# Moving the low-half subtractions of the gate/up, LoRA and down weights from GpSimd to the Vector engine

A Trainium2 kernel in raw Bass, reviewed for correctness before it was run.

## The reference

~~~python
import numpy as np
import jax
import jax.numpy as jnp
def _softmax(x, axis=-1):
    return jax.nn.softmax(x, axis=axis)
def _gelu(x):
    return jax.nn.gelu(x, approximate=True)
def _silu(x):
    return jax.nn.silu(x)
def _sigmoid(x):
    return jax.nn.sigmoid(x)
def _layernorm(x, axis=-1, eps=1e-05):
    m = jnp.mean(x, axis=axis, keepdims=True)
    v = jnp.var(x, axis=axis, keepdims=True)
    return (x - m) / jnp.sqrt(v + eps)
def _scatter_add(tgt, idx, src, axis=0):
    return tgt.at[idx].add(src)
def _segment_sum(src, seg, n):
    return jax.ops.segment_sum(src, seg, n)
kernel_name = 'mk_adaln_ffn_d2_seqx_r8_170805'
def setup_inputs(seed: int=0):
    np.random.seed(seed)
    _w = jnp.asarray
    def _rec_inputs():
        import jax
        import jax.numpy as jnp
        _rk = jax.random.key(seed)
        x = -0.000125 + 0.9999 * jax.random.normal(jax.random.fold_in(_rk, 1), (64, 32, 512), jnp.float32)
        _lenS = 32 - jax.random.randint(jax.random.fold_in(_rk, 7), (64,), 0, max(1, 32 // 4) + 1, jnp.int32)
        _lenS2 = 32 - jax.random.randint(jax.random.fold_in(_rk, 8), (64,), 0, max(1, 32 // 4) + 1, jnp.int32)
        itok_B_3_7 = jax.random.randint(jax.random.fold_in(_rk, 11), (64,), 3, 8, jnp.int32)
        itok_B_2_6 = jax.random.randint(jax.random.fold_in(_rk, 12), (64,), 2, 7, jnp.int32)
        return (x, itok_B_3_7, itok_B_2_6)
    x, itok_B_3_7, itok_B_2_6 = _rec_inputs()
    def _L0_cond_setup():
        import jax, jax.numpy as jnp
        import numpy as np
        MAX_LORAS, OUT, IN = (8, 512, 512)
        B, S = (4, 256)
        key = jax.random.key(seed)
        k1, k2, k3 = jax.random.split(key, 3)
        x = jax.random.normal(k1, (B, S, IN), dtype=jnp.float32)
        weight = jax.random.normal(k2, (MAX_LORAS, OUT, IN), dtype=jnp.float32) * 0.02
        adapter_ids = jax.random.randint(k3, (B,), 0, MAX_LORAS, dtype=jnp.int32)
        return {'x': x, 'weight': weight, 'adapter_ids': adapter_ids}
    _L0_cond_all = _L0_cond_setup()
    _L0_cond_in = {k: v for k, v in _L0_cond_all.items() if k in ('weight',)}
    del _L0_cond_all
    def _L0_ffn_setup():
        import jax, jax.numpy as jnp
        import numpy as np
        B, T, D_IN, D_OUT = (8, 256, 512, 512)
        N_LORAS, RANK = (16, 32)
        SCALING = 1.0
        key = jax.random.key(seed)
        ks = jax.random.split(key, 8)
        std = 1.0 / D_IN ** 0.5
        x = jax.random.normal(ks[0], (B, T, D_IN), dtype=jnp.float32)
        idx = jax.random.randint(ks[1], (B,), 0, N_LORAS)
        gate = jax.nn.one_hot(idx, N_LORAS, dtype=jnp.float32)
        kernel = jax.random.normal(ks[2], (D_IN, D_OUT), dtype=jnp.float32) * std
        bias = jnp.zeros((D_OUT,), dtype=jnp.float32)
        lora_A = jax.random.normal(ks[3], (N_LORAS, RANK, D_IN), dtype=jnp.float32) * std
        lora_B = jax.random.normal(ks[4], (N_LORAS, D_OUT, RANK), dtype=jnp.float32) * 0.01
        lora_A_shared = jax.random.normal(ks[5], (RANK, D_IN), dtype=jnp.float32) * std
        lora_B_shared = jax.random.normal(ks[6], (D_OUT, RANK), dtype=jnp.float32) * 0.01
        return {'x': x, 'gate': gate, 'kernel': kernel, 'bias': bias, 'lora_A': lora_A, 'lora_B': lora_B, 'lora_A_shared': lora_A_shared, 'lora_B_shared': lora_B_shared}
    _L0_ffn_all = _L0_ffn_setup()
    _L0_ffn_in = {k: v for k, v in _L0_ffn_all.items() if k in ('gate', 'kernel', 'bias', 'lora_A', 'lora_B', 'lora_A_shared', 'lora_B_shared')}
    del _L0_ffn_all
    def _L1_cond_setup():
        import jax, jax.numpy as jnp
        import numpy as np
        B, N, H, F = (4, 64, 512, 1376)
        L, R, RANK = (1, 16, 16)
        SCALE = 0.5
        key = jax.random.key(seed)
        ks = jax.random.split(key, 12)
        nrm = lambda k, shape, fan: jax.random.normal(k, shape, jnp.float32) * fan ** (-0.5)
        inp = {'x': jax.random.normal(ks[0], (B, N, H), jnp.float32), 'W_gate': nrm(ks[1], (F, H), H), 'W_up': nrm(ks[2], (F, H), H), 'W_down': nrm(ks[3], (H, F), F), 'A_gate': nrm(ks[4], (L, R, RANK, H), H), 'B_gate': nrm(ks[5], (L, R, F, RANK), RANK), 'A_up': nrm(ks[6], (L, R, RANK, H), H), 'B_up': nrm(ks[7], (L, R, F, RANK), RANK), 'A_down': nrm(ks[8], (L, R, RANK, F), F), 'B_down': nrm(ks[9], (L, R, H, RANK), RANK), 'lora_indices': jax.random.randint(ks[10], (B,), 0, R), 'layer_idx': 0}
        return inp
    _L1_cond_all = _L1_cond_setup()
    _L1_cond_in = {k: v for k, v in _L1_cond_all.items() if k in ('W_gate', 'W_up', 'W_down', 'A_gate', 'B_gate', 'A_up', 'B_up', 'A_down', 'B_down')}
    del _L1_cond_all
    def _L1_ffn_setup():
        import jax, jax.numpy as jnp
        import numpy as np
        RANKS = (8, 16, 32, 64)
        TOPK = 1
        SCALING = 1.0 / 4
        key = jax.random.key(seed)
        ks = jax.random.split(key, 7)
        D_IN, D_OUT, MAX_R, N_RANKS = (512, 512, 64, len(RANKS))
        B_, S_ = (4, 256)
        return {'hidden_states': jax.random.normal(ks[0], (B_, S_, D_IN), jnp.float32), 'W': jax.random.normal(ks[1], (D_OUT, D_IN), jnp.float32) * 0.02, 'b': jax.random.normal(ks[2], (D_OUT,), jnp.float32) * 0.02, 'A': jax.random.normal(ks[3], (MAX_R, D_IN), jnp.float32) * 0.02, 'B': jnp.zeros((D_OUT, MAX_R), jnp.float32) + jax.random.normal(ks[4], (D_OUT, MAX_R), jnp.float32) * 0.02, 'gate_w': jax.random.normal(ks[5], (N_RANKS, D_IN), jnp.float32) * 0.02, 'gate_b': jax.random.normal(ks[6], (N_RANKS,), jnp.float32) * 0.02}
    _L1_ffn_all = _L1_ffn_setup()
    _L1_ffn_in = {k: v for k, v in _L1_ffn_all.items() if k in ('W', 'b', 'A', 'B', 'gate_w', 'gate_b')}
    del _L1_ffn_all
    return {'x': x, 'itok_B_3_7': itok_B_3_7, 'itok_B_2_6': itok_B_2_6, 'L0_cond_weight': _L0_cond_in['weight'], 'L0_ffn_gate': _L0_ffn_in['gate'], 'L0_ffn_kernel': _L0_ffn_in['kernel'], 'L0_ffn_bias': _L0_ffn_in['bias'], 'L0_ffn_lora_A': _L0_ffn_in['lora_A'], 'L0_ffn_lora_B': _L0_ffn_in['lora_B'], 'L0_ffn_lora_A_shared': _L0_ffn_in['lora_A_shared'], 'L0_ffn_lora_B_shared': _L0_ffn_in['lora_B_shared'], 'L1_cond_W_gate': _L1_cond_in['W_gate'], 'L1_cond_W_up': _L1_cond_in['W_up'], 'L1_cond_W_down': _L1_cond_in['W_down'], 'L1_cond_A_gate': _L1_cond_in['A_gate'], 'L1_cond_B_gate': _L1_cond_in['B_gate'], 'L1_cond_A_up': _L1_cond_in['A_up'], 'L1_cond_B_up': _L1_cond_in['B_up'], 'L1_cond_A_down': _L1_cond_in['A_down'], 'L1_cond_B_down': _L1_cond_in['B_down'], 'L1_ffn_W': _L1_ffn_in['W'], 'L1_ffn_b': _L1_ffn_in['b'], 'L1_ffn_A': _L1_ffn_in['A'], 'L1_ffn_B': _L1_ffn_in['B'], 'L1_ffn_gate_w': _L1_ffn_in['gate_w'], 'L1_ffn_gate_b': _L1_ffn_in['gate_b']}
def reference(x, itok_B_3_7, itok_B_2_6, L0_cond_weight, L0_ffn_gate, L0_ffn_kernel, L0_ffn_bias, L0_ffn_lora_A, L0_ffn_lora_B, L0_ffn_lora_A_shared, L0_ffn_lora_B_shared, L1_cond_W_gate, L1_cond_W_up, L1_cond_W_down, L1_cond_A_gate, L1_cond_B_gate, L1_cond_A_up, L1_cond_B_up, L1_cond_A_down, L1_cond_B_down, L1_ffn_W, L1_ffn_b, L1_ffn_A, L1_ffn_B, L1_ffn_gate_w, L1_ffn_gate_b):
    import jax
    import jax.numpy as jnp
    def _L0_cond_ref(x, weight, adapter_ids):
        import jax, jax.numpy as jnp
        import numpy as np
        MAX_LORAS, OUT, IN = (8, 512, 512)
        B, S = (4, 256)
        w = weight[adapter_ids]
        return jnp.einsum('bsi,boi->bso', x, w)
    def _L0_ffn_ref(x, gate, kernel, bias, lora_A, lora_B, lora_A_shared, lora_B_shared):
        import jax, jax.numpy as jnp
        import numpy as np
        B, T, D_IN, D_OUT = (8, 256, 512, 512)
        N_LORAS, RANK = (16, 32)
        SCALING = 1.0
        base_out = jnp.matmul(x, kernel) + bias
        b = gate.shape[0]
        x_flat = x.reshape(b, -1, x.shape[-1])
        A_eff = jnp.einsum('bn,nri->bri', gate, lora_A)
        B_eff = jnp.einsum('bn,nor->bor', gate, lora_B)
        Ax = jnp.einsum('bri,bti->btr', A_eff, x_flat)
        delta_flat = jnp.einsum('bor,btr->bto', B_eff, Ax)
        Ax_s = jnp.einsum('ri,bti->btr', lora_A_shared, x_flat)
        delta_flat = delta_flat + jnp.einsum('or,btr->bto', lora_B_shared, Ax_s)
        delta = delta_flat.reshape(x.shape[:-1] + (kernel.shape[-1],))
        return base_out + (SCALING * delta).astype(base_out.dtype)
    def _L1_cond_ref(x, W_gate, W_up, W_down, A_gate, B_gate, A_up, B_up, A_down, B_down, lora_indices, layer_idx):
        import jax, jax.numpy as jnp
        import numpy as np
        B, N, H, F = (4, 64, 512, 1376)
        L, R, RANK = (1, 16, 16)
        SCALE = 0.5
        def lora_add(base, inp, A, B):
            Ab = A[layer_idx][lora_indices]
            Bb = B[layer_idx][lora_indices]
            t = jnp.einsum('bri,bni->bnr', Ab, inp)
            return base + jnp.einsum('bor,bnr->bno', Bb, t) * SCALE
        gate = lora_add(jnp.einsum('bnh,fh->bnf', x, W_gate), x, A_gate, B_gate)
        up = lora_add(jnp.einsum('bnh,fh->bnf', x, W_up), x, A_up, B_up)
        act = jax.nn.silu(gate) * up
        down = lora_add(jnp.einsum('bnf,hf->bnh', act, W_down), act, A_down, B_down)
        return down
    def _L1_ffn_ref(hidden_states, W, b, A, B, gate_w, gate_b):
        import jax, jax.numpy as jnp
        import numpy as np
        RANKS = (8, 16, 32, 64)
        TOPK = 1
        SCALING = 1.0 / 4
        bsz, seq, d_in = hidden_states.shape
        out = jnp.einsum('bsd,od->bso', hidden_states, W) + b
        x = hidden_states.reshape(-1, d_in)
        scores = x @ gate_w.T + gate_b
        probs = jax.nn.softmax(scores, axis=-1)
        routing_weights, selected = jax.lax.top_k(probs, TOPK)
        routing_weights = routing_weights / jnp.sum(routing_weights, axis=-1, keepdims=True)
        lora_outputs = jnp.stack([x @ A[:r, :].T @ B[:, :r].T for r in RANKS], axis=1)
        sel = jnp.take_along_axis(lora_outputs, selected[:, :, None], axis=1)
        final = jnp.sum(sel * routing_weights[:, :, None], axis=1)
        return out + final.reshape(bsz, seq, -1)
    x = x + _L0_ffn_ref(_L0_cond_ref(x, L0_cond_weight, itok_B_3_7), L0_ffn_gate, L0_ffn_kernel, L0_ffn_bias, L0_ffn_lora_A, L0_ffn_lora_B, L0_ffn_lora_A_shared, L0_ffn_lora_B_shared)
    x = x + _L1_ffn_ref(_L1_cond_ref(x, L1_cond_W_gate, L1_cond_W_up, L1_cond_W_down, L1_cond_A_gate, L1_cond_B_gate, L1_cond_A_up, L1_cond_B_up, L1_cond_A_down, L1_cond_B_down, itok_B_2_6, 0), L1_ffn_W, L1_ffn_b, L1_ffn_A, L1_ffn_B, L1_ffn_gate_w, L1_ffn_gate_b)
    return x
_drawn_inputs = setup_inputs
def setup_inputs(seed=0):
    import zlib
    import numpy as np
    out = dict(_drawn_inputs(seed))
    spreads = {'L0_ffn_bias': (0.0, 0.1)}
    factors = {'L1_ffn_b': 3.572, 'L1_ffn_gate_b': 25.065}
    for name, (base, spread) in spreads.items():
        noise = np.random.default_rng([zlib.crc32(name.encode()), seed]).standard_normal(out[name].shape)
        drawn = base * np.exp(spread * noise) if base else spread * noise
        out[name] = jnp.asarray(drawn.astype(out[name].dtype))
    for name, factor in factors.items():
        out[name] = (out[name] * factor).astype(out[name].dtype)
    return out
~~~

## The kernel before

This version passed the check below.

Parts that the change does not touch are left out, as marked.

~~~python
from contextlib import ExitStack
import numpy as np
import concourse.bass as bass
from concourse import mybir
F32 = mybir.dt.float32
F32R = mybir.dt.float32r
I32 = mybir.dt.int32
U32 = mybir.dt.uint32
ACT = mybir.ActivationFunctionType
ALU = mybir.AluOpType
AX = mybir.AxisListType
P = 128
ITEMS, ITEM_T, D = 64, 32, 512
TOKENS = ITEMS * ITEM_T
C = D // P
N_COND = 8
GROUPS, N_LORA, RANK0 = 8, 16, 32
BI = 4
BT = BI * ITEM_T
NBLK = (ITEMS + N_COND * (BI - 1)) // BI
SLOTS = NBLK * BI
F = 1376
NF = -(-F // P)
N_ADP, RANK1 = 16, 16
GI = P // RANK1
GT = GI * ITEM_T
RANKS = (8, 16, 32, 64)
RMAX = RANKS[-1]
NR = len(RANKS)
RS = RMAX + NR
LINKS = 9 + NR
SORTED = 23
TB = 512
NTB = TOKENS // TB
NGT = TB // GT
SUB = TB // P
UNROLL = 4
RING = 4
AHEAD = RING
GPB = TB * GROUPS // TOKENS
R2 = GPB * RANK0
STAB = 3 * P
FIX = 3 * D
CONST_W = {
# ... lines 45 to 48 left out
CONST_AT = {}
# ... lines 50 to 53 left out
CONST_N = _at
CONST_EARLY = CONST_AT["item_mask"]
# ... lines 56 to 81 left out
def two_layers(nc, a, out):
    with ExitStack() as ctx:
# ... lines 84 to 93 left out
        def psum(name, shape):
            return ctx.enter_context(nc.psum_tensor(name, list(shape), F32))
        def sem(name):
            return ctx.enter_context(nc.semaphore(name))
# ... lines 98 to 184 left out
        tok_at = top["at"]
        tok = sb("tok", [P, SUB, D], F32)
        tokf = sb("x_t", [P, C, TB], F32, at=tok_at)
        ht_hi, ht_lo = pair("ht", [P, C, TB])
# ... lines 189 to 194 left out
        r64_lo = sb("r64_lo", [RMAX, TB], F32R)
        fix = sb("fix", [P, NGT, FIX], F32)
        at_hi, at_lo = pair("at", [P, 2, D])
        tm_at = top["at"]
# ... lines 199 to 203 left out
        be = sb("be", [2 * R2, D], F32R, at=be_at)
        bd_hi, bd_lo = pair("bd", [P, NGT, D])
        gu_raw = sb("gu_raw", [P, 2 * D], F32)
        gu_at = top["at"]
        gu_hi, gu_lo = pair("gu", [P, 2, 2 * D])
        dn_raw = sb("dn_raw", [P, D], F32)
        dn_hi, dn_lo = pair("dn", [P, 2, D])
        ab = sb("ab", [P, 2, NGT, STAB], F32)
        bu_hi, bu_lo = pair("bu", [P, 2, NGT, 2 * P])
        ad_hi, ad_lo = pair("ad", [P, 2, NGT * P])
        scores_at = top["at"]
# ... lines 215 to 219 left out
        r64 = sb("r64", [2 * R2, TB], F32, at=r64_at)
        soft = sb("soft", [P, 12, SUB, NR], F32)
        mexp = sb("mexp", [P, SUB, RMAX], F32, at=tm_at)
        main_top = top["at"]
        assert main_top <= nc.sbuf_usable_end
# ... lines 225 to 234 left out
        A_BANK = (psT, psG, psT, psX)
        def cst(name, rows=P):
            return const[0:rows, CONST_AT[name]:CONST_AT[name] + CONST_W[name]]
        h0_dram = nc.dram_tensor("h0_scratch", [TOKENS + SLOTS * ITEM_T, D], F32, kind="Internal").ap()
        names = """ids0_in const_in shared_in gate_in small_in lora_a_in lora_b_in kraw_in late_in
# ... lines 240 to 243 left out
            w_hi_s w_lo_s xs_in0 xs_in1 xs_in2 xs_in3 xs_ps xs_hi xs_lo c_ps c_out c_st0 c_st1 c_st2 c_st3
            wf_hi_s wf_lo_s rb_lo_s
            h0_in h0t_ps h0t_hi h0t_lo ae_s be_s ae_l be_l x_in t0_ps t0_m t0_hi t0_lo x1_ps x1_f x1_hi_s x1_lo_s
            idx_b fix_in at_ps at_hi_s at_lo_s tg_ps tg_m tg_hi_s tg_lo_s bd_hi_s bd_lo_s
            idx_r gu_in dn_in ab_in0 ab_in1 gu_hi_s gu_lo_s bu_hi_s bu_lo_s dn_hi_s dn_lo_s
            ad_ps ad_hi_s ad_lo_s gate_ps up_ps silu_s act_f_s act_hi_s act_lo_s td_ps dn_ps
            td_m td_hi_s td_lo_s h_ps h_hi_s h_lo_s r_ps r_sb sc_ps sc_v exp_s soft_v mexp_s mask_ps
            xa_m xa_hi xa_lo lin_ps x1_sum_s out_ps out_v out_st""".split()
        S = {n: sem(n) for n in names}
# ... lines 253 to 255 left out
        def alone(eng):
            eng.wait_ge(S["const_in"], 16)
        def last(fc, before=0):
            return isinstance(fc, int) and fc == NF - 1 - before
        def chunks(eng, body, head, tail):
            rounds = (NF - head - tail) // UNROLL
            for fc in range(head):
                body(fc, fc // 2, fc % 2)
            with eng.Fori(0, rounds) as i:
                for k in range(head, head + UNROLL):
                    body(UNROLL * i + k, UNROLL // 2 * i + k // 2, k % 2)
            for fc in range(head + UNROLL * rounds, NF):
                body(fc, fc // 2, fc % 2)
        def multiplied(eng):
            eng.wait_ge(S["c_ps"], NBLK)
# ... lines 271 to 277 left out
        def ae_of(t):
            return a_eff[:, :, bass.ds(t * R2, R2)].unsqueeze(2).broadcast_to([P, C, 2, R2])
        def doubled(ae):
            return ae[:].rearrange("p c (k n) -> p c k n", k=2)
        @block.sync
        def _(sp):
# ... lines 284 to 308 left out
            scattered(sp)
            h0_rows = h0_dram[0:TOKENS, :].rearrange("(t s p) d -> t p s d", s=SUB, p=P)
            def load_h0(t):
                sp.wait_ge(S["x1_hi_s"], C * t)
# ... lines 313 to 321 left out
            def body(t, more):
                def load_gu(fc, n):
                    sp.wait_ge(S["gu_hi_s"], n)
                    sp.wait_ge(S["gu_lo_s"], n)
                    sp.dma_start(gu_raw[:], a["gu"][bass.ds(fc, 1), :, :].rearrange("f p n -> (f p) n")
                                 ).then_inc(S["gu_in"], 16)
                def load(fc, j, par):
                    n = NF * t + fc
                    if not last(fc):
                        load_gu(fc + 1, n + 1)
                    sp.wait_ge(S["dn_hi_s"], n)
                    sp.wait_ge(S["dn_lo_s"], n)
                    sp.dma_start(dn_raw[:], a["dn"][bass.ds(fc, 1), :, :].rearrange("f p n -> (f p) n")
                                 ).then_inc(S["dn_in"], 16)
                load_gu(0, NF * t)
                chunks(sp, load, 2, 1)
                if more:
                    load_h0(t + 1)
# ... lines 340 to 349 left out
        def _(pool):
            def low(dst, x, hi, s):
                pool.tensor_tensor(dst, x, hi, ALU.subtract).then_inc(s, 1)
            def gather(b):
                ring = b % RING
# ... lines 355 to 372 left out
            pool.wait_ge(S["ae_s"], 1)
            low(doubled(ae_lo), ae_of(0), doubled(ae_hi), S["ae_l"])
            multiplied(pool)
            pool.wait_ge(S["idx_tab_ready"], 1)
            def rows(fc, par, n):
                pool.tensor_copy(idx_row[:, par, :].unsqueeze(2), idx_blk[:, :, bass.ds(fc, 1)]
                                 ).then_inc(S["idx_r"], 1)
                count = value(pool, n + 1)
                alone(pool)
                pool.wait_ge(S["idx_r"], count)
                for g in range(NGT):
                    pool.indirect_dma_start(ab[:, par, g, :], None, a["ab"],
                                            bass.IndirectOffsetOnAxis(idx_row[:, par, g:g + 1], 0)
                                            ).then_inc(S[f"ab_in{par}"], 16)
            def open_block(t):
                even, odd, fixed = (value(pool, 16 * NGT * k * t) for k in (NF // 2 + 1, NF // 2, 1))
                alone(pool)
                pool.wait_ge(S["ab_in0"], even)
                pool.wait_ge(S["ab_in1"], odd)
                pool.wait_ge(S["fix_in"], fixed)
                pool.tensor_copy(idx_blk[:], idx_tab[:, bass.ds(t * NGT, NGT), :]).then_inc(S["idx_b"], 1)
                copied, turned, split = value(pool, t + 1), value(pool, 4 * t), value(pool, t)
                alone(pool)
                pool.wait_ge(S["idx_b"], copied)
                pool.wait_ge(S["at_ps"], turned)
                pool.wait_ge(S["bd_hi_s"], split)
                pool.wait_ge(S["bd_lo_s"], split)
                for g in range(NGT):
                    pool.indirect_dma_start(fix[:, g, :], None, a["fix"],
                                            bass.IndirectOffsetOnAxis(idx_blk[:, g, NF:NF + 1], 0)
                                            ).then_inc(S["fix_in"], 16)
                if isinstance(t, int):
                    scattered(pool)
                    pool.wait_ge(S["beff_ps"], NTB // 2)
                used = value(pool, NF * t)
                alone(pool)
                pool.wait_ge(S["bu_hi_s"], used)
                pool.wait_ge(S["bu_lo_s"], used)
                pool.wait_ge(S["ad_ps"], used)
                rows(0, 0, NF * t)
                rows(1, 1, NF * t + 1)
                if not isinstance(t, int):
                    pool.wait_ge(S["ae_s"], t + 1)
                    low(doubled(ae_lo), ae_of(t), doubled(ae_hi), S["ae_l"])
            open_block(0)
            pool.wait_ge(S["lb_lo_s"], 1)
            pool.wait_ge(S["wf_hi_s"], 1)
            low(wf_lo[:], wf_raw[:], wf_hi[:], S["wf_lo_s"])
            pool.wait_ge(S["wf_hi_s"], 2)
            low(ra_lo[:], ra_raw[:], ra_hi[:], S["wf_lo_s"])
            pool.wait_ge(S["wf_lo_s"], 1)
            def body(t, more):
                def low_gu(par, n):
                    pool.wait_ge(S["gu_hi_s"], n + 1)
                    low(gu_lo[:, par, :], gu_raw[:], gu_hi[:, par, :], S["gu_lo_s"])
                    pool.wait_ge(S["bu_hi_s"], n + 1)
                    low(bu_lo[:, par], ab[:, par, :, P:STAB], bu_hi[:, par], S["bu_lo_s"])
                low_gu(0, NF * t)
                pool.wait_ge(S["bd_hi_s"], t + 1)
                low(bd_lo[:], fix[:, :, 2 * D:FIX], bd_hi[:], S["bd_lo_s"])
                def step(fc, j, par):
                    n = NF * t + fc
                    if not last(fc):
                        low_gu(1 - par, n + 1)
                    pool.wait_ge(S["dn_hi_s"], n + 1)
                    low(dn_lo[:, par, :], dn_raw[:], dn_hi[:, par, :], S["dn_lo_s"])
                    if not last(fc) and not last(fc, 1):
                        used = value(pool, n + 1)
                        alone(pool)
                        pool.wait_ge(S["bu_hi_s"], used)
                        pool.wait_ge(S["bu_lo_s"], used)
                        pool.wait_ge(S["ad_ps"], used)
                        rows(fc + 2, par, n + 2)
                chunks(pool, step, 1, 2)
                if more:
                    open_block(t + 1)
            token_blocks(pool, body)
        @block.scalar
        def _(act):
            def high(dst, x, s):
                act.activation(dst, x, ACT.Copy).then_inc(s, 1)
            act.wait_ge(S["shared_in"], 16)
            high(sh_hi[:], sh[:], S["sh_hi_s"])
            for c in range(C):
                act.wait_ge(S["kern_ps"], c + 1)
                act.activation(kfold[:, c, :], psD[:, c, :], ACT.Copy).then_inc(S["kfold_s"], 1)
            def high_w(e):
                act.wait_ge(S[f"w_in{e}"], 16)
                high(w_hi[:, e, :], w_raw[:, e, :], S["w_hi_s"])
            def high_xs(b):
                act.wait_ge(S["xs_ps"], b + 1)
                if b >= AHEAD:
                    act.wait_ge(S["c_ps"], b - AHEAD + 1)
                high(xs_hi[:, b % AHEAD, :], (psG, psU)[b % 2][:], S["xs_hi"])
            high_w(0)
            high_xs(0)
            high_xs(1)
            high_w(1)
            high_xs(2)
            high_xs(3)
            high_w(2)
            high_w(3)
            for b in range(NBLK):
                if b + AHEAD < NBLK:
                    high_xs(b + AHEAD)
# ... lines 478 to 511 left out
            def body(t, more):
                act.wait_ge(S["t0_m"], t + 1)
                high(r64_hi[:], r64[:], S["t0_hi"])
                def high_gu(par, n, free, gathers):
                    act.wait_ge(S["gu_in"], 16 * (n + 1))
                    act.wait_ge(S["up_ps"], free)
                    high(gu_hi[:, par, :], gu_raw[:], S["gu_hi_s"])
                    act.wait_ge(S[f"ab_in{par}"], 16 * NGT * gathers)
                    high(bu_hi[:, par], ab[:, par, :, P:STAB], S["bu_hi_s"])
                high_gu(0, NF * t, NF * t, (NF // 2 + 1) * t + 1)
                act.wait_ge(S["fix_in"], 16 * NGT * (t + 1))
                act.wait_ge(S["h_ps"], C * t)
                high(bd_hi[:], fix[:, :, 2 * D:FIX], S["bd_hi_s"])
                for o in range(C):
                    act.wait_ge(S["x1_f"], C * t + o + 1)
# ... lines 527 to 537 left out
                high(at_hi[:, 1, :], A_BANK[3][:], S["at_hi_s"])
                def step(fc, j, par):
                    n = NF * t + fc
                    first = isinstance(fc, int) and fc == 0
                    if not last(fc):
                        high_gu(1 - par, n + 1, n, (NF // 2 + par) * t + j + par + 1)
                    if first:
# ... lines 545 to 549 left out
                    act.wait_ge(S["dn_in"], 16 * (n + 1))
                    high(dn_hi[:, par, :], dn_raw[:], S["dn_hi_s"])
                    act.wait_ge(S["gate_ps"], n + 1)
                    act.wait_ge(S["act_f_s"], n)
                    act.activation(silu[:], psG[:], ACT.Silu).then_inc(S["silu_s"], 1)
                    act.wait_ge(S["act_f_s"], n + 1)
                    high(act_hi[:, par, :], act_f[:], S["act_hi_s"])
                chunks(act, step, 1, 1)
                act.wait_ge(S["td_m"], t + 1)
                high(td_hi[:], tm[:], S["td_hi_s"])
# ... lines 560 to 570 left out
                act.wait_ge(S["sc_v"], t + 1)
                act.activation(soft[:, 2], soft[:, 1], ACT.Exp).then_inc(S["exp_s"], 1)
                act.wait_ge(S["xa_m"], t + 1)
                high(r64_hi[0:RMAX], r64[0:RMAX], S["xa_hi"])
# ... lines 575 to 579 left out
        def _(dve):
            def low(dst, x, hi, s):
                dve.tensor_tensor(dst, x, hi, ALU.subtract).then_inc(s, 1)
            done = [0]
            def then(ins):
# ... lines 585 to 589 left out
            dve.wait_ge(S["sh_hi_s"], 1)
            low(sh_lo[:], sh[:], sh_hi[:], S["sh_lo_s"])
            dve.wait_ge(S["const_in"], 16)
            dve.tensor_scalar(onehot[:], cst("adapter_no", ITEMS), ids0f[:], None, ALU.is_equal
                              ).then_inc(S["ids_f"], 1)
            dve.wait_ge(S["sort_ps1"], 1)
            then(dve.tensor_tensor(over[:], psX[0:ITEMS, N_COND:2 * N_COND].unsqueeze(2)
                                   .broadcast_to([ITEMS, N_COND, ITEMS // BI]),
                                   cst("fours", ITEMS).unsqueeze(1).broadcast_to([ITEMS, N_COND, ITEMS // BI]),
                                   ALU.is_gt))
            then(dve.tensor_reduce(nblk[:], over[:], AX.X, ALU.add))
            then(dve.tensor_tensor(earlier[:], nblk[:].unsqueeze(1).broadcast_to([ITEMS, N_COND, N_COND]),
                                   cst("earlier", ITEMS).rearrange("p (a b) -> p a b", a=N_COND), ALU.mult))
            then(dve.tensor_reduce(start[:], earlier[:], AX.X, ALU.add))
# ... lines 604 to 610 left out
            square = [ITEMS, N_COND, N_COND]
            then(dve.tensor_tensor(ahead[:], key[:].unsqueeze(1).broadcast_to(square),
                                   key[:].unsqueeze(2).broadcast_to(square), ALU.is_lt))
            then(dve.tensor_reduce(w_slot[:], ahead[:], AX.X, ALU.add))
            square[0] = 1
            then(dve.tensor_tensor(at_slot[:], w_slot[0:1].unsqueeze(1).broadcast_to(square),
                                   cst("adapter_no", 1).unsqueeze(2).broadcast_to(square), ALU.is_equal))
            then(dve.tensor_tensor(order_n[:], at_slot[:], cst("adapter_no", 1).unsqueeze(1).broadcast_to(square),
                                   ALU.mult))
            then(dve.tensor_reduce(order_f[:], order_n[:], AX.X, ALU.add))
# ... lines 621 to 625 left out
            then(dve.tensor_tensor(item_s[:], item_g[:], dummy[:], ALU.add))
            quad = cst("quadrant").unsqueeze(1).broadcast_to([P, NBLK, BI])
            dve.tensor_tensor(sel_g[:], item_g[:].rearrange("p (b j) -> p b j", j=BI), quad, ALU.mult)
            then(dve.tensor_tensor(sel_s[:], item_s[:].rearrange("p (b j) -> p b j", j=BI), quad, ALU.mult))
# ... lines 630 to 638 left out
            def low_w(e):
                dve.wait_ge(S["w_hi_s"], e + 1)
                low(w_lo[:, e, :], w_raw[:, e, :], w_hi[:, e, :], S["w_lo_s"])
            def low_xs(b):
                dve.wait_ge(S["xs_hi"], b + 1)
                low(xs_lo[:, b % AHEAD, :], (psG, psU)[b % 2][:], xs_hi[:, b % AHEAD, :], S["xs_lo"])
            def evacuate(b):
                dve.wait_ge(S["c_ps"], b + 1)
# ... lines 647 to 657 left out
            for b in range(NBLK):
# ... lines 659 to 665 left out
                    dve.wait_ge(S["kfold_s"], C)
                    dve.tensor_tensor(kraw[:], kfold[:], kraw[:], ALU.add).then_inc(S["kern_f"], 1)
                if b == 14:
                    dve.wait_ge(S["la_hi_s"], 1)
                    low(la_lo[:], lora_a[:], la_hi[:], S["la_lo_s"])
                if b == NBLK - AHEAD:
                    dve.wait_ge(S["gate_in"], 16)
                    dve.wait_ge(S["xs_ps"], NBLK)
                    dve.tensor_tensor(gsel[:].rearrange("p k (g r) -> p (k g) r", r=RANK0),
                                      cst("delta").unsqueeze(1).broadcast_to([P, 4 * GROUPS, RANK0]),
                                      gate_v[:].rearrange("p k g -> p (k g)").unsqueeze(2)
                                      .broadcast_to([P, 4 * GROUPS, RANK0]), ALU.mult).then_inc(S["gsel_f"], 1)
                if b == NBLK - AHEAD + 1:
                    dve.wait_ge(S["g_hi_s"], 1)
                    low(g_lo[:], gsel[:], g_hi[:], S["g_lo_s"])
                if b == 11:
                    dve.wait_ge(S["small_in"], 48)
                    dve.tensor_copy(ids1f[:], ids1[:]).then_inc(S["idx_v"], 1)
                    dve.wait_ge(S["idx_v"], 1)
                    dve.tensor_scalar(idx_base[:], ids1f[:], float(RANK1), cst("rank_row"), ALU.mult, ALU.add
                                      ).then_inc(S["idx_v"], 1)
                    dve.wait_ge(S["idx_v"], 2)
                    dve.tensor_tensor(idx_tab[:], idx_base[:].unsqueeze(2).broadcast_to([P, GROUPS, NF + 1]),
                                      cst("chunk_row").unsqueeze(1).broadcast_to([P, GROUPS, NF + 1]), ALU.add
                                      ).then_inc(S["idx_tab_ready"], 1)
            dve.wait_ge(S["lb_hi_s"], 1)
            low(lb_lo[:], lora_b[:], lb_hi[:], S["lb_lo_s"])
            dve.wait_ge(S["kern_hi"], 1)
            low(k_lo[:], kraw[:], k_hi[:], S["kern_lo"])
            for j in range(NTB // 2):
                dve.wait_ge(S["beff_ps"], j + 1)
                dve.tensor_copy(b_eff[:, 2 * j + 1, :], psD[R2:2 * R2, j, :]).then_inc(S["beff_odd"], 1)
            def low_h0(t, c):
                dve.wait_ge(S["h0t_hi"], C * t + c + 1)
                low(ht_lo[:, c, :], H0_BANK[c][:], ht_hi[:, c, :], S["h0t_lo"])
            dve.wait_ge(S["wf_hi_s"], 3)
            low(rb[RMAX:2 * RMAX], rb_raw[RMAX:2 * RMAX], rb[RMAX:2 * RMAX], S["rb_lo_s"])
            for c in range(C):
                low_h0(0, c)
            def body(t, more):
                def low_at(k):
                    dve.wait_ge(S["at_hi_s"], 4 * t + k + 1)
                    low(at_lo[:, k % 2, :], A_BANK[k][:], at_hi[:, k % 2, :], S["at_lo_s"])
                dve.wait_ge(S["t0_ps"], t + 1)
                dve.tensor_tensor(r64[:], psX[:], cst("group_mask"), ALU.mult).then_inc(S["t0_m"], 1)
                dve.wait_ge(S["be_s"], t + 1)
                low(be[R2:2 * R2].unsqueeze(1), b_eff[:, bass.ds(t, 1), :], be[0:R2].unsqueeze(1), S["be_l"])
                dve.wait_ge(S["t0_hi"], t + 1)
                low(r64_lo[:], r64[0:R2], r64_hi[0:R2], S["t0_lo"])
                dve.wait_ge(S["x_in"], 16 * (t + 1))
                dve.wait_ge(S["x1_sum_s"], C * t)
                for o in range(C):
                    dve.wait_ge(S["x1_ps"], C * t + o + 1)
                    dve.scalar_tensor_tensor(out=tokf[:, o, :], in0=psD[:, o, :], scalar=bias[:, o:o + 1],
                                             in1=tokf[:, o, :], op0=ALU.add, op1=ALU.add).then_inc(S["x1_f"], 1)
                    dve.wait_ge(S["x1_hi_s"], C * t + o + 1)
                    low(x1_lo[:, o, :], tokf[:, o, :], x1_hi[:, o, :], S["x1_lo_s"])
                    if o < 2:
                        low_at(o)
                def masked(ps, s):
                    dve.tensor_tensor(tm[:].rearrange("p (g n) -> p g n", g=NGT),
                                      ps.rearrange("p (g n) -> p g n", g=NGT),
                                      cst("item_mask").unsqueeze(1).broadcast_to([P, NGT, GT]),
                                      ALU.mult).then_inc(s, 1)
                def ranks(k):
                    dve.wait_ge(S["tg_ps"], 2 * t + k + 1)
                    masked(psD[:, k, :], S["tg_m"])
                    if k == 0:
                        low_at(2)
                    dve.wait_ge(S["tg_hi_s"], 2 * t + k + 1)
                    low(tg_lo[:, k, :], tm[:], tg_hi[:, k, :], S["tg_lo_s"])
                ranks(0)
                low_at(3)
                dve.wait_ge(S["tg_lo_s"], 2 * t + 1)
                ranks(1)
                def step(fc, j, par):
                    n = NF * t + fc
                    dve.wait_ge(S["ad_hi_s"], n + 1)
                    low(ad_lo[:, par, :], psX[:, 0:NGT * P], ad_hi[:, par, :], S["ad_lo_s"])
                    dve.wait_ge(S["silu_s"], n + 1)
                    dve.wait_ge(S["up_ps"], n + 1)
                    dve.wait_ge(S["act_lo_s"], n)
                    dve.tensor_tensor(act_f[:], psU[:], silu[:], ALU.mult).then_inc(S["act_f_s"], 1)
                    dve.wait_ge(S["act_hi_s"], n + 1)
                    low(act_lo[:, par, :], act_f[:], act_hi[:, par, :], S["act_lo_s"])
                chunks(dve, step, 0, 1)
                dve.wait_ge(S["td_ps"], NF * (t + 1))
                dve.wait_ge(S["tg_lo_s"], 2 * (t + 1))
                masked(psT[:], S["td_m"])
                dve.wait_ge(S["td_hi_s"], t + 1)
                low(td_lo[:], tm[:], td_hi[:], S["td_lo_s"])
                for o in range(C):
                    dve.wait_ge(S["h_hi_s"], C * t + o + 1)
                    low(ht_lo[:, o, :], psD[:, o, :], ht_hi[:, o, :], S["h_lo_s"])
                for o in range(C):
                    dve.tensor_tensor(x1_sum[:, o, :], x1_hi[:, o, :], x1_lo[:, o, :], ALU.add
                                      ).then_inc(S["x1_sum_s"], 1)
                links = [0]
                def link(ins):
                    links[0] += 1
                    ins.then_inc(S["soft_v"], 1)
                    dve.wait_ge(S["soft_v"], LINKS * t + links[0])
                sc = soft[:, 0]
                e = soft[:, 2]
                prob = soft[:, 3]
                dve.wait_ge(S["sc_ps"], t + 1)
                link(dve.tensor_copy(sc, psG[:, 0:SUB * NR].rearrange("p (s r) -> p s r", s=SUB)))
                link(dve.tensor_reduce(soft[:, 4, :, 0], sc, AX.X, ALU.max))
                dve.tensor_tensor(soft[:, 1], sc, soft[:, 4, :, 0:1].broadcast_to([P, SUB, NR]), ALU.subtract
                                  ).then_inc(S["sc_v"], 1)
                dve.wait_ge(S["exp_s"], t + 1)
                link(dve.tensor_reduce(soft[:, 5, :, 0], e, AX.X, ALU.add))
                link(dve.reciprocal(soft[:, 5, :, 1], soft[:, 5, :, 0]))
                link(dve.tensor_tensor(prob, e, soft[:, 5, :, 1:2].broadcast_to([P, SUB, NR]), ALU.mult))
                link(dve.tensor_reduce(soft[:, 6, :, 0], prob, AX.X, ALU.max))
                link(dve.reciprocal(soft[:, 6, :, 1], soft[:, 6, :, 0]))
                dve.tensor_tensor(soft[:, 7, :, 0], soft[:, 6, :, 0], soft[:, 6, :, 1], ALU.mult)
                link(dve.tensor_tensor(soft[:, 8], prob, soft[:, 6, :, 0:1].broadcast_to([P, SUB, NR]), ALU.is_ge))
                link(dve.tensor_scalar(soft[:, 9], soft[:, 8], -1.0, 1.0, ALU.mult, ALU.add))
                link(dve.tensor_copy(soft[:, 10, :, 0], soft[:, 7, :, 0]))
                for k in range(1, NR):
                    link(dve.tensor_tensor(soft[:, 10, :, k], soft[:, 10, :, k - 1], soft[:, 9, :, k - 1], ALU.mult))
                assert links[0] == LINKS
                lo = 0
                dve.wait_ge(S["mask_ps"], SUB * t)
                for k, hi in enumerate(RANKS):
                    last = dve.tensor_copy(mexp[:, :, lo:hi],
                                           soft[:, 10, :, k:k + 1].broadcast_to([P, SUB, hi - lo]))
                    lo = hi
                    last.then_inc(S["mexp_s"], 1)
                dve.wait_ge(S["mask_ps"], SUB * (t + 1))
                dve.wait_ge(S["r_sb"], 2 * (t + 1))
                dve.tensor_tensor(r64[0:RMAX], psU[0:RMAX, :], scores[0:RMAX, :], ALU.mult).then_inc(S["xa_m"], 1)
                dve.wait_ge(S["xa_hi"], 2 * t + 1)
                low(r64_lo[:], r64[0:RMAX], r64_hi[0:RMAX], S["xa_lo"])
                dve.wait_ge(S["x1_sum_s"], C * (t + 1))
                def finish(o):
                    dve.wait_ge(S["out_ps"], C * t + o + 1)
                    dve.scalar_tensor_tensor(out=ob[:, o, :], in0=psD[:, o, :], scalar=bias[:, C + o:C + o + 1],
                                             in1=x1_sum[:, o, :], op0=ALU.add, op1=ALU.add).then_inc(S["out_v"], 1)
                for c in range(C):
                    if more:
                        low_h0(t + 1, c)
                    if c:
                        finish(c - 1)
                finish(C - 1)
            token_blocks(dve, body)
        @block.tensor
        def _(pe):
            ident = cst("ident")
            def product(ps, w, x, start, stop):
                (wh, wl), (xh, xl) = w, x
                pe.matmul(ps, wh, xh, start=start, stop=False, skip_group_check=True)
                pe.matmul(ps, wh, xl, start=False, stop=False, skip_group_check=True)
                return pe.matmul(ps, wl, xh, start=False, stop=stop, skip_group_check=True)
            def both(hi, lo, *ix):
                return hi[ix], lo[ix]
            al = slice(None)
            pe.wait_ge(S["const_in"], 16)
            pe.wait_ge(S["ids_f"], 1)
            pe.matmul(psX[0:ITEMS, 0:N_COND], cst("before", ITEMS), onehot[:], start=True, stop=True)
            pe.matmul(psX[0:ITEMS, N_COND:2 * N_COND], cst("ones", ITEMS)[:, 0:ITEMS], onehot[:],
                      start=True, stop=True).then_inc(S["sort_ps1"], 1)
            def fold(c):
                pe.wait_ge(S["sh_lo_s"], 1)
                product(psD[:, c, :], both(sh_hi, sh_lo, al, 0, slice(c * P, c * P + P)),
                        both(sh_hi, sh_lo, al, 1, al), True, True).then_inc(S["kern_ps"], 1)
            fold(0)
            fold(1)
# ... lines 835 to 900 left out
            def turn_h0(t):
# ... lines 902 to 904 left out
                for c in range(C):
                    if c == C - 1:
                        pe.wait_ge(S["xa_m"], t)
                    for s in range(SUB):
                        mm = pe.transpose(H0_BANK[c][:, s * P:s * P + P], tok[:, s, c * P:c * P + P], ident)
                    mm.then_inc(S["h0t_ps"], 1)
            turn_h0(0)
            def body(t, more):
                def turn_a(k):
                    ps = A_BANK[k]
                    for c in range(C):
                        at = (k // 2) * D + c * P
                        mm = pe.transpose(ps[:, c * P:c * P + P], fix[:, k % 2, at:at + P], ident)
                    mm.then_inc(S["at_ps"], 1)
                pe.wait_ge(S["ae_l"], t + 1)
# ... lines 920 to 956 left out
                def down(par, n, opens, closes):
# ... lines 958 to 964 left out
                    mm.then_inc(S["td_ps"], 1)
                    pe.wait_ge(S["dn_lo_s"], n)
                    for o in range(C):
                        mm = product(psD[:, o, :], both(dn_hi, dn_lo, al, par, slice(o * P, o * P + P)),
                                     both(act_hi, act_lo, al, par, al), opens, False)
                    mm.then_inc(S["dn_ps"], 1)
                def step(fc, j, par):
                    n = NF * t + fc
                    first = isinstance(fc, int) and fc == 0
                    def turn_down():
                        pe.wait_ge(S["ad_lo_s"], n)
                        for g in range(NGT):
                            mm = pe.transpose(psX[:, g * P:g * P + P], ab[:, par, g, 0:P], ident)
                        mm.then_inc(S["ad_ps"], 1)
                    def gate_or_up(k, ps):
                        for c in range(C):
                            at = k * D + c * P
                            product(ps[:], both(gu_hi, gu_lo, al, par, slice(at, at + P)),
                                    both(x1_hi, x1_lo, al, c, al), c == 0, False)
                    pe.wait_ge(S["bu_hi_s"], n + 1)
                    if not first:
                        turn_down()
                    pe.wait_ge(S["gu_lo_s"], n + 1)
                    pe.wait_ge(S["silu_s"], n)
                    gate_or_up(0, psG)
# ... lines 990 to 994 left out
                    if first:
                        pe.wait_ge(S["tg_lo_s"], 2 * t + 2)
                    pe.wait_ge(S["bu_lo_s"], n + 1)
                    for k, (ps, s) in enumerate(((psG, "gate_ps"), (psU, "up_ps"))):
                        for g in range(NGT):
                            cols = slice(g * GT, g * GT + GT)
                            mm = product(ps[:, cols], both(bu_hi, bu_lo, al, par, g, slice(k * P, k * P + P)),
                                         both(tg_hi, tg_lo, al, k, cols), False, True)
                        mm.then_inc(S[s], 1)
                    if not first:
                        down(1 - par, n, isinstance(fc, int) and fc == 1, False)
                chunks(pe, step, 2, 1)
                down((NF - 1) % 2, NF * (t + 1), False, True)
                pe.wait_ge(S["td_hi_s"], t + 1)
                pe.wait_ge(S["td_lo_s"], t + 1)
                pe.wait_ge(S["bd_lo_s"], t + 1)
                for o in range(C):
                    for g in range(NGT):
                        cols = slice(g * GT, g * GT + GT)
                        mm = product(psD[:, o, cols], both(bd_hi, bd_lo, al, g, slice(o * P, o * P + P)),
                                     both(td_hi, td_lo, al, cols), False, True)
                    mm.then_inc(S["h_ps"], 1)
                pe.wait_ge(S["wf_lo_s"], 2)
                pe.wait_ge(S["rb_lo_s"], 1)
                for c in range(C):
# ... lines 1020 to 1031 left out
                pe.wait_ge(S["r_sb"], count)
                for s in range(SUB):
                    mm = pe.transpose(psG[:, s * NR:(s + 1) * NR], scores[RMAX:RS, s * P:(s + 1) * P],
                                      ident[RMAX:RS, RMAX:RS])
# ... lines 1036 to 1039 left out
                alone(pe)
                pe.wait_ge(S["mexp_s"], count)
                for s in range(SUB):
                    pe.transpose(psU[0:RMAX, s * P:(s + 1) * P], mexp[:, s, :], ident).then_inc(S["mask_ps"], 1)
                linear(3).then_inc(S["lin_ps"], 1)
                if more:
# ... lines 1046 to 1054 left out
def kernel(**inputs):
# ... lines 1056 to 1103 left out
    drams = {k[3:]: nc.dram_tensor(k, w.shape, mybir.dt.from_np(w.dtype), kind="ExternalInput").ap()
             for k, w in arrays.items()}
    out = nc.dram_tensor("out_t", (NTB, P, C * TB), F32, kind="ExternalOutput").ap()
# ... lines 1107 to 1110 left out
~~~

## The change

The kernel splits each fp32 weight chunk into a rounded high half and a remainder, so that three float32r matmuls recover fp32 accuracy. This change takes the remainder subtractions for `gu`, `bu`, `dn` and `bd` off GpSimd and gives them to the Vector engine, which is faster at two-input elementwise work. GpSimd then issues the indirect gathers and computes its remaining `ae`, `wf` and `ra` remainders. The Vector engine's chunk loop takes the head and tail split the GpSimd loop used, so that the final chunk can skip the prefetch.

~~~diff
--- before.py
+++ after.py
@@ -421,22 +421,10 @@
             pool.wait_ge(S["wf_hi_s"], 2)
             low(ra_lo[:], ra_raw[:], ra_hi[:], S["wf_lo_s"])
             pool.wait_ge(S["wf_lo_s"], 1)
             def body(t, more):
-                def low_gu(par, n):
-                    pool.wait_ge(S["gu_hi_s"], n + 1)
-                    low(gu_lo[:, par, :], gu_raw[:], gu_hi[:, par, :], S["gu_lo_s"])
-                    pool.wait_ge(S["bu_hi_s"], n + 1)
-                    low(bu_lo[:, par], ab[:, par, :, P:STAB], bu_hi[:, par], S["bu_lo_s"])
-                low_gu(0, NF * t)
-                pool.wait_ge(S["bd_hi_s"], t + 1)
-                low(bd_lo[:], fix[:, :, 2 * D:FIX], bd_hi[:], S["bd_lo_s"])
                 def step(fc, j, par):
                     n = NF * t + fc
-                    if not last(fc):
-                        low_gu(1 - par, n + 1)
-                    pool.wait_ge(S["dn_hi_s"], n + 1)
-                    low(dn_lo[:, par, :], dn_raw[:], dn_hi[:, par, :], S["dn_lo_s"])
                     if not last(fc) and not last(fc, 1):
                         used = value(pool, n + 1)
                         alone(pool)
                         pool.wait_ge(S["bu_hi_s"], used)
@@ -701,8 +689,9 @@
             dve.wait_ge(S["wf_hi_s"], 3)
             low(rb[RMAX:2 * RMAX], rb_raw[RMAX:2 * RMAX], rb[RMAX:2 * RMAX], S["rb_lo_s"])
             for c in range(C):
                 low_h0(0, c)
+            dve.wait_ge(S["wf_lo_s"], 1)
             def body(t, more):
                 def low_at(k):
                     dve.wait_ge(S["at_hi_s"], 4 * t + k + 1)
                     low(at_lo[:, k % 2, :], A_BANK[k][:], at_hi[:, k % 2, :], S["at_lo_s"])
@@ -721,8 +710,13 @@
                     dve.wait_ge(S["x1_hi_s"], C * t + o + 1)
                     low(x1_lo[:, o, :], tokf[:, o, :], x1_hi[:, o, :], S["x1_lo_s"])
                     if o < 2:
                         low_at(o)
+                def low_gu(par, n):
+                    dve.wait_ge(S["gu_hi_s"], n + 1)
+                    low(gu_lo[:, par, :], gu_raw[:], gu_hi[:, par, :], S["gu_lo_s"])
+                    dve.wait_ge(S["bu_hi_s"], n + 1)
+                    low(bu_lo[:, par], ab[:, par, :, P:STAB], bu_hi[:, par], S["bu_lo_s"])
                 def masked(ps, s):
                     dve.tensor_tensor(tm[:].rearrange("p (g n) -> p g n", g=NGT),
                                       ps.rearrange("p (g n) -> p g n", g=NGT),
                                       cst("item_mask").unsqueeze(1).broadcast_to([P, NGT, GT]),
@@ -733,23 +727,30 @@
                     if k == 0:
                         low_at(2)
                     dve.wait_ge(S["tg_hi_s"], 2 * t + k + 1)
                     low(tg_lo[:, k, :], tm[:], tg_hi[:, k, :], S["tg_lo_s"])
+                low_gu(0, NF * t)
                 ranks(0)
                 low_at(3)
                 dve.wait_ge(S["tg_lo_s"], 2 * t + 1)
                 ranks(1)
+                dve.wait_ge(S["bd_hi_s"], t + 1)
+                low(bd_lo[:], fix[:, :, 2 * D:FIX], bd_hi[:], S["bd_lo_s"])
                 def step(fc, j, par):
                     n = NF * t + fc
+                    if not last(fc):
+                        low_gu(1 - par, n + 1)
                     dve.wait_ge(S["ad_hi_s"], n + 1)
                     low(ad_lo[:, par, :], psX[:, 0:NGT * P], ad_hi[:, par, :], S["ad_lo_s"])
+                    dve.wait_ge(S["dn_hi_s"], n + 1)
+                    low(dn_lo[:, par, :], dn_raw[:], dn_hi[:, par, :], S["dn_lo_s"])
                     dve.wait_ge(S["silu_s"], n + 1)
                     dve.wait_ge(S["up_ps"], n + 1)
                     dve.wait_ge(S["act_lo_s"], n)
                     dve.tensor_tensor(act_f[:], psU[:], silu[:], ALU.mult).then_inc(S["act_f_s"], 1)
                     dve.wait_ge(S["act_hi_s"], n + 1)
                     low(act_lo[:, par, :], act_f[:], act_hi[:, par, :], S["act_lo_s"])
-                chunks(dve, step, 0, 1)
+                chunks(dve, step, 1, 2)
                 dve.wait_ge(S["td_ps"], NF * (t + 1))
                 dve.wait_ge(S["tg_lo_s"], 2 * (t + 1))
                 masked(psT[:], S["td_m"])
                 dve.wait_ge(S["td_hi_s"], t + 1)
@@ -788,12 +789,12 @@
                 assert links[0] == LINKS
                 lo = 0
                 dve.wait_ge(S["mask_ps"], SUB * t)
                 for k, hi in enumerate(RANKS):
-                    last = dve.tensor_copy(mexp[:, :, lo:hi],
-                                           soft[:, 10, :, k:k + 1].broadcast_to([P, SUB, hi - lo]))
+                    copied = dve.tensor_copy(mexp[:, :, lo:hi],
+                                             soft[:, 10, :, k:k + 1].broadcast_to([P, SUB, hi - lo]))
                     lo = hi
-                    last.then_inc(S["mexp_s"], 1)
+                    copied.then_inc(S["mexp_s"], 1)
                 dve.wait_ge(S["mask_ps"], SUB * (t + 1))
                 dve.wait_ge(S["r_sb"], 2 * (t + 1))
                 dve.tensor_tensor(r64[0:RMAX], psU[0:RMAX, :], scores[0:RMAX, :], ALU.mult).then_inc(S["xa_m"], 1)
                 dve.wait_ge(S["xa_hi"], 2 * t + 1)
~~~

## The check

The check is the build for the chip, then a run in the instruction-level simulator with its race detector on. The run must end, and the outputs must be finite and agree with the reference within bounds. The ways it can end:

A. it passes
B. a data race: two accesses to the same memory (SBUF, PSUM or DRAM) that nothing orders, a PSUM bank conflict among them
C. a semaphore race: a wait that different increments can meet, or an increment or clear that is not ordered with a wait and can change what the wait sees
D. deadlock or hang: instructions wait on each other for ever, whether the build finds the cycle, the simulator stops, or the run times out
E. NaN or inf turns up in an output or on the way
F. wrong values: finite, but they differ from the reference by more than the check allows
G. a read of memory that was never written or still holds another tile's data, or an access out of bounds
H. the build refuses the kernel: no space, an operand or instruction that the hardware rules do not allow, or a check of the builder such as low-precision accumulation
I. the chip stops the program with an error

## The review, before the run

The main risk is order. Each moved write loses GpSimd's program order and must find its ordering in semaphores the Vector engine waits on.

**Counts.** `NF` is 11. `chunks(dve, step, 1, 2)` runs chunk 0, then two rounds of four (1 to 8), then 9 and 10. `low_gu` runs once before `ranks(0)` and in steps 0 to 9, so `gu_lo_s` and `bu_lo_s` rise by 11 per block. `dn_lo_s` also rises by 11 and `bd_lo_s` by 1. These match the waits at `NF * t`, `n + 1` and `t + 1`. All increments of each semaphore moved together, so none has two producers. Parities are `k % 2` with k from 1 to 4, which is correct.

**Data into the moved ops.** Each still waits for `gu_hi_s`, `bu_hi_s`, `bd_hi_s` or `dn_hi_s`. ScalarE raises these only after the matching DMA wait, so the raw buffers have landed.

**Overwriting the low buffers.**
- `gu_lo` and `bu_lo` for chunk n+1 replace chunk n-1. ScalarE waited for `up_ps` at n before raising `gu_hi_s`, and PE reads both operands before that increment.
- `bd_lo` follows `act.wait_ge(S["h_ps"], C * t)`.
- `dn_lo` has the same `dn_hi_s` guard as before.

**Overwriting the raw buffers.** SP still waits for both halves before reloading `gu_raw` and `dn_raw`. GpSimd's gather into `ab` waits for `bu_hi_s`, `bu_lo_s` and `ad_ps`. The `fix` gather waits for `at_ps`, `bd_hi_s` and `bd_lo_s`. `idx_row` is rewritten only after `bu_hi_s` has reached n+1, which implies its earlier gather ended. GpSimd can now run ahead, but these waits bound it.

**Deadlock, block entry.** `low_gu(0, NF * t)` needs only ScalarE's `high_gu(0, ...)`, which comes before its `bd_hi` and `x1` work. ScalarE's step 0 needs the second `gu` load, and SP holds that until `gu_lo_s` is n+1. That increment comes before `ranks(0)`, so a `tg_hi` placed after `high_gu(1)` cannot close a cycle.

**Deadlock, step n.** `low_gu(n+1)` needs `up_ps` at n and the gather of chunk n+1. That gather needs `bu_lo_s` and `ad_ps` at n. PE supplies `ad_ps` in step n-1, using `ad_lo_s` at n-1. Every edge points to an earlier step or to an earlier instruction of the same step. `dn_lo` follows `ad_lo`; `dn_hi` precedes the SiLU on ScalarE, so that order is consistent.

**Entry wait.** `dve.wait_ge(S["wf_lo_s"], 1)` depends on `open_block(0)` and `wf_hi_s`. Neither needs the Vector body.

**Least trusted place.** This is the overlay of prologue buffers on the main-phase low buffers, whose allocation lines are not shown. GpSimd's old wait for `wf_lo_s` at 1 is copied to the Vector engine, which covers `wf_raw`. It does not cover GpSimd's second read, of `ra_raw`. An overlap of `ra_raw` with a low buffer was formerly a same-engine hazard and would now be cross-engine.

The code guards such same-engine reuse elsewhere, for example `dve.wait_ge(S["tg_lo_s"], 2 * t + 1)` before `tm` is rewritten. A wait of 1 therefore suggests that `ra_raw` does not lie there. From `bu_lo` of chunk 2 on, the gather chain proves that read finished. ScalarE's prologue reads are covered by `wf_hi_s` at 3, and PE's by `x1_ps`.

**Python scope.** `step` now calls `last(fc)`. The local variable `last` in the same body is renamed `copied`, so the closure finds the helper. No other assignment to `last` is visible on the Vector side.

**Types and numerics.** It is the same fp32 subtraction into float32r that this engine already does for `x1_lo` and `ad_lo`. Shapes agree: `[P, 2D]`, `[P, NGT, 2P]`, `[P, NGT, D]` and `[P, D]`. All operands start at partition 0, so the quadrant hang described in the Trainium skill's VectorE page does not arise. No moved operand is in PSUM.

Chances: A 86, B 6, C 1, D 3, E 0.5, F 1, G 0.5, H 2, I 0.
Forecast: A

## The result

The version passed the check. It also gave the right result on a Trainium2 chip.

## An earlier try

An earlier version of this change failed with a data race:

~~~text
RaceCondition: Single-core race (core 0)
WRITE(gu_lo_143) without proper synchronization with prior op READ(wf_raw_163) which is Pool instruction #60, but this WRITE is only synchronized with Pool instructions through #54.
Prior Instruction I-822 :  PL TensorTensor wait:S[wf_hi_s]>=1 out=[dt.float32r@wf_lo_60_set:[[2048, 128], [1, 2048]]] in=[dt.float32@wf_raw_163_set:[[2048, 128], [1, 2048]], dt.float32r@wf_hi_116_set:[[2048, 128], [1, 2048]]] op=AluOpType.subtract  update:S[wf_lo_s]++1
Current Instruction I-2093 : DVE TensorTensor wait:S[gu_hi_s]>=R[DVE_tmp_2090] out=[dt.float32r@gu_lo_143_set:[[2048, 128], [1, 1024]]] in=[dt.float32@gu_raw_141_set:[[1024, 128], [1, 1024]], dt.float32r@gu_hi_142_set:[[2048, 128], [1, 1024]]] op=AluOpType.subtract  update:S[gu_lo_s]++1
~~~

From that version to this one:

~~~diff
--- before.py
+++ after.py
@@ -684,18 +684,19 @@
                 dve.wait_ge(S["beff_ps"], j + 1)
                 dve.tensor_copy(b_eff[:, 2 * j + 1, :], psD[R2:2 * R2, j, :]).then_inc(S["beff_odd"], 1)
             def low_h0(t, c):
                 dve.wait_ge(S["h0t_hi"], C * t + c + 1)
                 low(ht_lo[:, c, :], H0_BANK[c][:], ht_hi[:, c, :], S["h0t_lo"])
             dve.wait_ge(S["wf_hi_s"], 3)
             low(rb[RMAX:2 * RMAX], rb_raw[RMAX:2 * RMAX], rb[RMAX:2 * RMAX], S["rb_lo_s"])
             for c in range(C):
                 low_h0(0, c)
+            dve.wait_ge(S["wf_lo_s"], 1)
             def body(t, more):
                 def low_at(k):
                     dve.wait_ge(S["at_hi_s"], 4 * t + k + 1)
                     low(at_lo[:, k % 2, :], A_BANK[k][:], at_hi[:, k % 2, :], S["at_lo_s"])
                 dve.wait_ge(S["t0_ps"], t + 1)
                 dve.tensor_tensor(r64[:], psX[:], cst("group_mask"), ALU.mult).then_inc(S["t0_m"], 1)
                 dve.wait_ge(S["be_s"], t + 1)
                 low(be[R2:2 * R2].unsqueeze(1), b_eff[:, bass.ds(t, 1), :], be[0:R2].unsqueeze(1), S["be_l"])
                 dve.wait_ge(S["t0_hi"], t + 1)
~~~

## Which parts matter

Each of these was run through the same check:

- the change without its part at lines 425 to 438 (from `def low_gu(par, n):`) of the kernel before: failed with a data race ("RaceCondition: Single-core race (core 0) / READ(gu_raw_141) without proper synchronization with prior op WRITE(gu_raw_141) that updates gu_in to 32, but this READ only waited on gu_in >= 16. The prior op is SDMA packets on HWDGE queue of SP (qSPDynamicHW) engines 0,1,2,3,4,5,6,7,8,9,10,11,12,13,14,15 (#25 on engine 0). / Prior Instruction I-319 :  SP DMACopy wait:S[gu_lo_s]>=R[SP_tmp_315] out=[dt.float32@gu_raw_141_set:[[1024, 128], [1, 1024]]] in=[dt.float32@in_gu_set+131072:[[1024, 128], [1, 1024]]] queue=qSPDynamicHW mode=Copy oob_is_err=True cce_op=A")
- the change without its part at lines 741 to 745 (from `def step(fc, j, par):`) of the kernel before: deadlocked ("DeadlockException: Deadlock detected! / simulate(): machine quiescent with 6 timeline(s) still parked — deadlock: /   core 0 I-1383: parked on SemWait { wait: SyncWait { sync_type: semaphore, id: 193, ant_name: Some("gu_in"), wait_mode: sem_ge_reg, wait_value: None, wait_reg: Some("Activation_tmp_1380") }, receive_overhead_ns: 4 }")

## Why

The kernel holds because, apart from one overlay, the moved subtractions were already ordered by semaphores: those they wait on are raised by ScalarE, and those they raise are waited on by PE and by SP or GpSimd. Moving the producer needed one new wait, one set of producers, and a production for every chunk. Three runs bear on these points.

**The overlay of prologue buffers.** `gu_lo` shares memory with `wf_raw`, which the earlier try's message shows. On GpSimd the subtraction that reads `wf_raw` and the later writes of `gu_lo` sat in one stream, with `pool.wait_ge(S["wf_lo_s"], 1)` between them. With the writes on the Vector engine that wait no longer covers them. The earlier try lacked `dve.wait_ge(S["wf_lo_s"], 1)`. It failed because the write was synchronized with GpSimd only through #54, while the read was #60. Adding that line is the whole difference to the passing version. The value 1 covers the first increment of `wf_lo_s`, the `wf_lo` subtraction, but not the second, which reads `ra_raw`. The passing run found no race there. It does not settle whether `ra_raw` lies elsewhere or is covered by some other wait.

**One producer per semaphore.** `load_gu(fc, n)` reloads `gu_raw` once `gu_hi_s` and `gu_lo_s` reach n. With GpSimd's copy of the code left in, both engines raise `gu_lo_s`, twice per chunk. The wait for 1 is then met by the faster engine while the slower one may still have to read. The detector reported this on `gu_raw`: a read that had waited for `gu_in` at 16 was not ordered with the load that brings it to 32. The source offset of 131072 elements is 128 × 1024, which is chunk 1. In the version that passed, only the Vector engine raises `gu_lo_s`, by 1 + 10 = 11 per block, which is `NF`.

**Every chunk needs its remainder.** The part left out starts at `def step`, where the `bd_lo` lines were inserted, so it appears to take those as well as the additions in the Vector engine's `step`; of the moved calls only `low_gu(0, NF * t)` then remains. In the first block `gu_lo_s` then stops at 1.
- The holder is SP. Its chunk 0 step loads chunk 1. At the top of its chunk 1 step, `load_gu(2, 2)` waits for `gu_lo_s` at 2, before the DMA that would raise `gu_in` to 48.
- The waiter is ScalarE. At the top of its chunk 1 step, `high_gu` for chunk 2 waits for `gu_in` at 48.
- The missing increment belongs to `low_gu(1 - par, n + 1)` at the top of the Vector engine's step 0.

The message names ScalarE parked on `gu_in`. It prints a register rather than the value, so 48 comes from counting the code.

**Reuse of the low buffers.** Writing `gu_lo` and `bu_lo` for chunk n+1 replaces chunk n-1. `low_gu` first waits for `gu_hi_s`, which ScalarE raises only after `act.wait_ge(S["up_ps"], free)` with `free` equal to n. `bd_lo` follows `bd_hi_s`, and so `act.wait_ge(S["h_ps"], C * t)`. GpSimd's gathers into `ab` keep their waits on `bu_hi_s`, `bu_lo_s` and `ad_ps`. The wait on `bu_lo_s` used to be on GpSimd's own work and is now a true cross-engine wait. Dropping it was not run.

**The rename.** If `last = dve.tensor_copy(...)` had stayed in `body`, Python would treat `last` as local there. `step` would then find it unassigned when `chunks` runs, and tracing would stop with an error. This follows from Python's scoping and was not run.

**Probably not load-bearing.** `chunks(dve, step, 0, 1)` also gives two rounds of four, with a tail of 8, 9 and 10 and the same parities. By the count it would do the same work; not run.

## On a chip

The version also gave the right result on a Trainium2 chip, so this result is not left open for the inputs used there. Nothing shown measures speed. The skill's SBUF page says a Vector instruction with two SBUF inputs contends with a GpSimd instruction that reads SBUF, so whether the move saves time is open.

## The review in hindsight

The forecast was right. The deciding step was to treat the overlay as a hazard that had changed from same-engine to cross-engine, and to see that the wait for `wf_lo_s` at 1 "is copied to the Vector engine, which covers `wf_raw`". The earlier try shows that this exact pair races without the line. "All increments of each semaphore moved together, so none has two producers" is the property whose loss produced the `gu_raw` race. The count of 11 per block is what the deadlocked run broke.

One step was weaker than its place in the argument. For `ra_raw` the review wrote "A wait of 1 therefore suggests that `ra_raw` does not lie there". That infers the memory layout from the care taken in nearby code. No printed line closes it, and the passing run closes only the outcome. The review did mark this as the least trusted place and put 6 on a race, which suits the gap.

## What to carry to other kernels

When work moves from one engine to another, list every buffer that shares memory with its outputs. For each, find the order that used to come from program order and waits on the old engine; here a wait on `wf_lo_s` had to be added on the new one. Then count the producers of each semaphore that moved. A second producer can let a reload start while a reader is still due, and a missing increment can park the loader and all that wait for it.
